# A change to a kernel

A Trainium2 kernel in raw Bass. Each change is traced through the code before it is run; then its result is given, and at the end why.

## The inputs

From the reference program:

~~~python
kernel_name = 'mk_flamingo_gated_d1_seqx_r4_f5d648'
~~~

The reference program's inputs, by name, type and shape:

~~~text
x: float32 [4, 512, 256]
ctx_2048: float32 [4, 512, 512]
g_xattn: float32 [1]
g_ffn: float32 [1]
L0_xattn_w_qkv: float32 [768, 256]
L0_xattn_w_proj: float32 [256, 256]
L0_xattn_b_proj: float32 [256]
L0_ffn_router_w: float32 [256, 8]
L0_ffn_w1: float32 [8, 256, 1024]
L0_ffn_w2: float32 [8, 1024, 256]
L0_ffn_bias: float32 [1, 1, 256]
~~~

## The kernel

This version passes the check below. Parts that the changes do not touch are left out, as marked.

~~~python
from contextlib import ExitStack
import concourse.bass as bass
from concourse import mybir
ALU = mybir.AluOpType
ACT = mybir.ActivationFunctionType
F32 = mybir.dt.float32
F32R = mybir.dt.float32r
BF16 = mybir.dt.bfloat16
U32 = mybir.dt.uint32
I32 = mybir.dt.int32
AX_X = mybir.AxisListType.X
P = 128
B, T, C = 4, 512, 256
H, D = 16, 16
TC = 512
NKEY = TC + T
KT = NKEY // P
QT = T // P
G, HG = 4, 4
NGROUP = B * G
E, F, TOPK = 8, 1024, 2
NTOK = B * T
CAP = NTOK // E
SLOTS = TOPK * CAP
NSLOT = E * SLOTS
ROW = C + TOPK + 1
NPART = 3
PAIRS = [(0, 0), (0, 1), (0, 2), (1, 0), (1, 1), (2, 0)]
KROWS = len(PAIRS) * D
AROWS = KROWS + NPART
EPS = 1e-5
ROOT_SEED = 1597463007.0
NEWTON = 3
NORM_LINKS = 6 + 3 * NEWTON
NOBODY = 1 << 20
DROPPED = 1 << 16
SLOTS_PER_GROUP = 16
STEPS = NGROUP * SLOTS_PER_GROUP
# ... lines 39 to 44 stand in the diff
    behind = 1 <= g <= NGROUP
    if behind and s == 1:
        yield "copy_out", g - 1
    if c < STEPS:
        yield "scores", c
    if 2 <= c <= STEPS and s % 2 == 0:
# ... lines 51 to 69 left out
class Tally:
    def __init__(self):
        self.n, self.reg, self.per = 0, None, 0
    def step(self, m=1):
        self.n += m
    def at(self, d=0):
        return self.n + d if self.reg is None else self.reg * self.per + (self.n + d)
    def begin(self, reg, per):
        self.reg, self.per, self.n0 = reg, per, self.n
    def end(self, turns):
        assert self.n - self.n0 == self.per, (self.n - self.n0, self.per)
        self.n, self.reg = self.n0 + self.per * turns, None
def build(nc, x_in, ctx_kT, ctx_v, g_x, g_f, w_qkvT, w_projT, b_proj, router_w, w1, w2, bias, out):
# ... lines 83 to 87 left out
    def sem(name):
        return stack.enter_context(nc.semaphore(name))
    with stack:
        ident = sb("ident", [P, P], F32)
# ... lines 92 to 96 left out
        gates = sb("gates", [P, 2], F32)
        tanh_g = sb("tanh_g", [P, 2], F32)
        b_row = sb("b_row", [P, C], F32)
        bias_row = sb("bias_row", [P, C], F32)
        x_sb = sb("x_sb", [P, B * QT, C], F32)
# ... lines 102 to 108 left out
        held = sb("held", [P, 2], F32)
        root_t = sb("root_t", [P, QT], F32)
        k6 = sb("k6", [P, H, NKEY], BF16, phase1)
        q6 = sb("q6", [P, H, T], BF16, phase1)
        v_stash = sb("v_stash", [P, 2, B, QT, C], F32, phase1)
        v_ones = sb("v_ones", [P, KT, H, 2 * D], F32, phase1)
# ... lines 115 to 117 left out
        w_p = sb("w_p", [P, 2, C], F32, phase1)
        w_r = sb("w_r", [P, 2, E], F32, phase1)
# ... lines 120 to 124 left out
        neg_parts = sb("neg_parts", [SLOTS_PER_GROUP, NPART, P], BF16, phase1)
# ... lines 126 to 140 left out
        parts = sb("parts", [P, NPART, 4, T], BF16, phase1)
        c_parts = sb("c_parts", [P, NPART, 2, T], BF16, phase1)
        empty = sb("empty", [P, ROW], F32, phase1)
        with ExitStack() as early:
            xn = sb("xn", [P, QT, C], F32, early)
            xnT = sb("xnT", [P, 2, T], F32, early)
            w_qkv = sb("w_qkv", [P, 2, 3 * C], F32, early)
            qk = sb("qk", [P, 4, T], F32, early)
            ctxk = sb("ctxk", [P, 2, T], F32, early)
# ... lines 150 to 159 left out
        w2_p.append([sb(f"w2_{h}1", [P, F // P, C], F32R, phase2) for h in ("hi", "lo")])
        hid = sb("hid", [P, 4, SLOTS], F32, phase2)
        hid_p = [sb(f"hid_{h}", [P, F // P, SLOTS], F32R, phase2) for h in ("hi", "lo")]
        y_sb = [sb(f"y_sb{i}", [P, SLOTS // P, C], F32, phase2) for i in range(2)]
        phase2.close()
        ps = stack.enter_context(nc.psum_tensor("ps", [P, 8, 512], F32))
        q_dram = nc.dram_tensor("q_parts", (B, NPART, C, T), BF16, kind="Internal").ap()
# ... lines 167 to 172 stand in the diff
        consts_done, empty_done, empty_out = sem("consts_done"), sem("empty_done"), sem("empty_out")
# ... lines 174 to 180 stand in the diff
        shift_in = [sem(f"shift_in{g}") for g in range(G)]
        s_ready, max_done = sem("max_scores_ready"), sem("max_done")
        st_ready, exp_done = sem("scores_ready"), sem("exp_done")
        pv_done, o_copied = sem("pv_done"), sem("o_copied")
        v_set = sem("v_set")
        misc_ready, misc_free = sem("misc_ready"), sem("misc_free")
        shift_done = sem("shift_parts_done")
        x1_done, xd_done = sem("x1_done"), sem("xd_done")
        lexp_done, hot_done, slot_done = sem("lexp_done"), sem("hot_done"), sem("slot_done")
        res_done, res_out, scattered = sem("residual_done"), sem("residual_stored"), sem("scattered")
        w_raw_in = [sem(f"w_raw_in{i}") for i in range(2)]
        xe_in = [sem(f"xe_in{i}") for i in range(2)]
        xeT_ready, xeT_done = sem("xeT_ready"), sem("xeT_done")
        w_hi, w1_lo, w2_lo = sem("w_hi"), sem("w1_lo"), sem("w2_lo")
        h_ready, h_out, hid_done = sem("h_ready"), sem("h_out"), sem("hid_done")
        hhi_done, y_ready, y_done = sem("hhi_done"), sem("y_ready"), sem("y_done")
        tok_done, added, rows_added = sem("tok_done"), sem("added"), sem("rows_added")
        xd_free = sem("xd_free")
        def bank(i, n=1):
            return ps[:, i, :] if n == 1 else ps[:, i:i + n, :]
# ... lines 201 to 203 left out
        MISC = bank(7)
        SPE = SLOTS // P
        FT = F // P
        def run_steps(eng, steps, tallies, turn=TURN):
            steps(0, turn)
            with eng.Fori(0, B - 1) as i:
                for t, per in tallies:
                    t.begin(i, per)
                steps(turn, turn + PERIOD, i)
                for t, per in tallies:
                    t.end(B - 1)
            steps(turn + PERIOD * (B - 1), STEPS + PERIOD)
# ... lines 216 to 249 stand in the diff
                sp.dma_start(w2_raw[k][:, :, :], w2[bass.ds(e, 1)].rearrange("a (k p) c -> p (a k) c", p=P)) \
                    .then_inc(w_raw_in[k], 16)
            def load_rows(e, k):
                sp.dma_start(xe[k][:, :, :], slot_dram[bass.ds(e * SLOTS, SLOTS), :]
                             .rearrange("(s p) c -> p s c", p=P)).then_inc(xe_in[k], 16)
            def load_group(b, g):
                for r, (pq, pk) in enumerate(PAIRS):
                    sp.dma_start(q6[r * D:(r + 1) * D, HG * g:HG * (g + 1), :],
                                 q_dram[bass.ds(b, 1), pq, HG * D * g:HG * D * (g + 1), :]
                                 .rearrange("a (h d) t -> d (a h) t", d=D)).then_inc(qk_in[g], 16)
# ... lines 260 to 282 stand in the diff
                        if what == "scores":
                            st.step(2)
                        elif what == "load":
# ... lines 286 to 293 stand in the diff
            sp.wait_ge(pv_done, NGROUP * KT)
            sp.wait_ge(scattered, B * QT * TOPK * 16)
            load_rows(0, 0)
            load_rows(1, 1)
            def reload(n, k):
# ... lines 299 to 301 left out
                sp.wait_ge(y_done, (n + 1) * SPE + 2)
# ... lines 303 to 308 left out
        def _(pool):
            link_n = Tally()
            def link(ins):
                ins.then_inc(chain_p, 1)
                link_n.step()
                pool.wait_ge(chain_p, link_n.at())
# ... lines 315 to 319 left out
            def copy(dst, src):
                names = {2: "p (a) -> p a", 3: "p (a b) -> p a b", 4: "p (a b c) -> p a b c"}[len(src.shape)]
                units = {k: 1 for k in "abc"[:len(src.shape) - 2]}
# ... lines 323 to 327 left out
            pool.sem_inc(cparts_out, 3 * 16)
            pool.sem_inc(xd_free, 1)
            pool.sem_inc(rows_added, 2)
            link(pool.memset(held_p[:, 9:10], 1.0))
            link(pool.memset(ident[:, :], 0.0))
            pool.affine_select(out=ident[:, :], in_=ident[:, :], compare_op=ALU.not_equal, fill=1.0, base=0,
                               pattern=[[-1, P]], channel_multiplier=1).then_inc(consts_done, 1)
# ... lines 335 to 344 left out
            link(pool.memset(empty[:, :], 0.0))
            pool.memset(empty[:, C + TOPK:ROW], float(NOBODY)).then_inc(empty_done, 1)
            def batch(b):
                pool.wait_ge(ctxk_in, (b + 1) * 16)
                pool.wait_ge(cparts_out, (b + 1) * (3 * 16))
                link(copy(c_parts[:, 0], ctxk[:, :, :]))
                link(pool.tensor_tensor(ctxk[:, :, :], ctxk[:, :, :], c_parts[:, 0], ALU.subtract))
# ... lines 352 to 365 stand in the diff
                    ins = copy(
                        v_ones[:, half * QT:(half + 1) * QT, HG * g:HG * (g + 1), 0:D],
# ... lines 368 to 375 stand in the diff
                link(pool.tensor_tensor(neg_m[:, :], neg_m[:, :], neg_parts[:, 0, :], ALU.subtract))
# ... lines 377 to 390 stand in the diff
                    pool.tensor_tensor(lo, raw, hi, ALU.subtract).then_inc(w1_lo, 1)
            def steps(c0, c1, i=0):
                for c in range(c0, c1):
                    for what, n in steps_at(c):
                        if what in SHARED:
                            turn.step()
                        if what == "norm2" and c >= STEPS:
                            cut_w1(0, 0)
                        if what == "values":
                            pv.step()
                        elif what == "set_v":
                            pool.wait_ge(pv_done, pv.at(-1 - 2 * KT))
                            set_v(i + n // G, n % G)
                        elif what == "turn_max":
                            pool.wait_ge(shift_in[(n - 1) % G], (i + ((n - 1) // G + 1)) * (16 * NPART))
# ... lines 406 to 412 stand in the diff
                                for k in range(TOPK):
                                    pool.indirect_dma_start(
                                        out=slot_dram, out_offset=bass.IndirectOffsetOnAxis(
                                            ap=slot_u[:, t, k:k + 1], axis=0),
                                        in_=xd[:, t, :], in_offset=None,
                                        bounds_check=NSLOT - 1, oob_is_err=False).then_inc(scattered, 16)
                            pool.wait_ge(xd_done, rt.at())
                            rows = x_sb[:, bass.ds(i * QT + n * QT, QT), :]
                            pool.tensor_tensor(rows, rows, spread(bias_row, QT), ALU.add).then_inc(res_done, 1)
                            pool.wait_ge(res_done, rt.at())
# ... lines 423 to 425 left out
                            pool.wait_ge(scattered, rt.at() * (QT * TOPK * 16))
                            touch(2).then_inc(xd_free, 1)
            run_steps(pool, steps, [(pv, G * KT), (turn, TURNS), (rt, 1), (link_n, 3 * G + 2)])
            def add_rows(n, k):
                pool.wait_ge(tok_done, n + 1)
                link(touch(8))
                for s in range(SPE):
                    pool.wait_ge(y_done, n * SPE + (s + 3))
# ... lines 434 to 440 left out
            pool.wait_ge(res_out, B * 16)
            with pool.Fori(0, (E - 2) // 2) as j:
# ... lines 443 to 446 left out
                add_rows(j * 2 + 1, 1)
                link_n.end((E - 2) // 2)
            cut_w1(E - 1, 1)
            add_rows(E - 2, 0)
            add_rows(E - 1, 1)
# ... lines 452 to 474 stand in the diff
                act.wait_ge(misc_ready, turn.at())
                return act.activation(dst, src, ACT.Copy, scale=scale).then_inc(misc_free, 1)
            def cut_high(n, k):
                act.wait_ge(w_raw_in[k], (n - k) * 16 + 32)
                for raw, part in ((w1_raw, w1_p), (w2_raw, w2_p)):
                    for hi, src in zip(pieces(part[k][0]), pieces(raw[k])):
                        act.activation(hi, src, ACT.Copy).then_inc(w_hi, 1)
# ... lines 482 to 487 stand in the diff
                        if what == "scores":
                            kt, pair = c % SLOTS_PER_GROUP // 2, c % 2
                            buf = pexp[kt % NP]
                            if pair == 0:
                                kt_n.step()
                                if c >= 2 * NP:
                                    act.wait_ge(pv_done, kt_n.at(-NP))
                            for j in range(2):
                                st.step()
                                act.wait_ge(st_ready, st.at())
                                act.activation(buf[:, 2 * pair + j, :], bank(4 + j), ACT.Exp).then_inc(exp_done, 1)
                        elif what == "copy_out":
                            oc.step()
                            act.wait_ge(pv_done, oc.at() * KT)
                            act.wait_ge(misc_ready, turn.at())
                            act.activation(o_t[:, :], bank(6), ACT.Copy).then_inc(o_copied, 1)
                        elif what == "turn_max":
                            act.wait_ge(shift_done, tmax.at())
# ... lines 506 to 509 left out
                            evict(x1T[:, int(what[-1]), :])
                        elif what in SHARED:
                            turn.step()
                        elif what == "top2":
                            rt.step()
                            act.wait_ge(misc_free, turn.at())
# ... lines 516 to 523 stand in the diff
                for f in range(FT):
                    act.wait_ge(h_ready, n * FT + (f + 1))
                    act.wait_ge(hid_done, n * FT + (f + 1))
                    act.activation(hid[:, f % 4, :], bank(2 + f % 4), ACT.Gelu_apprx_tanh).then_inc(h_out, 1)
                    act.wait_ge(h_out, n * FT + (f + 5))
                    act.activation(hid_p[0][:, f, :], hid[:, f % 4, :], ACT.Copy).then_inc(hhi_done, 1)
# ... lines 530 to 538 left out
        def _(dve):
            link_n = Tally()
            def link(ins):
                ins.then_inc(chain_v, 1)
                link_n.step()
                dve.wait_ge(chain_v, link_n.at())
            def hold():
                dve.tensor_copy(held[:, 0:1], held[:, 1:2]).then_inc(chain_v, 1)
# ... lines 547 to 549 left out
            def layer_norm(dst, b, done):
                hold()
                for t in range(QT):
                    ins = dve.bn_stats(stats[:, t, :], x_row(b, t))
                link(ins)
                hold()
                for t in range(QT):
                    ins = dve.bn_aggr(meanvar[:, t, :], stats[:, t, :])
                link(ins)
                link(dve.tensor_scalar(var[:, :], meanvar[:, :, 1], EPS, None, ALU.add))
                link(dve.tensor_scalar(rstd[:, :].bitcast(I32), var[:, :].bitcast(I32), -0.5, ROOT_SEED,
                                       ALU.mult, ALU.add))
                for _ in range(NEWTON):
                    link(dve.scalar_tensor_tensor(out=root_t[:, :], in0=rstd[:, :], scalar=-0.5, in1=rstd[:, :],
                                                  op0=ALU.mult, op1=ALU.mult))
                    link(dve.tensor_tensor(root_t[:, :], root_t[:, :], var[:, :], ALU.mult))
                    link(dve.scalar_tensor_tensor(out=rstd[:, :], in0=root_t[:, :], scalar=1.5, in1=rstd[:, :],
                                                  op0=ALU.add, op1=ALU.mult))
                for t in range(QT):
# ... lines 569 to 595 stand in the diff
                dve.wait_ge(s_ready, unit.at())
# ... lines 597 to 602 stand in the diff
            def per_row(x, n, shape):
                return x.rearrange("p (q o) -> p q o", o=1).to_broadcast(shape)
            def steps(c0, c1, i=0):
                for c in range(c0, c1):
                    for what, n in steps_at(c):
                        if what == "max":
                            row_max(n)
# ... lines 610 to 637 left out
                        elif what == "top2":
# ... lines 639 to 652 left out
                            for k in range(TOPK):
                                ins = dve.tensor_tensor(
# ... lines 655 to 659 left out
                            dve.tensor_copy(xd[:, :, C + TOPK:ROW].rearrange("p q o -> p (q o)"),
                                            token_no[:, bass.ds((i + n) * QT, QT)]).then_inc(xd_done, 1)
                        elif what == "ranks":
# ... lines 663 to 671 left out
                            dve.wait_ge(misc_free, turn.at())
# ... lines 673 to 678 left out
                        elif what in SHARED:
                            turn.step()
                        if what == "x1_t1" and c >= STEPS:
                            cut_w2(0, 0, 0)
                            cut_w2(0, 0, 1)
            def cut_w2(n, k, j):
# ... lines 685 to 692 stand in the diff
            def cut_rows(n, k):
                for c in range(2):
                    dve.wait_ge(xeT_ready, n * 2 + (c + 1))
                    link(dve.tensor_copy(xeT[0][:, c, :], bank(c)))
                    dve.tensor_tensor(xeT[1][:, c, :], bank(c), xeT[0][:, c, :], ALU.subtract).then_inc(xeT_done, 1)
                dve.wait_ge(rows_added, n + 1)
                dve.tensor_copy(tok_u[k][:, :], xe[k][:, :, ROW - 1]).then_inc(tok_done, 1)
            def results(n, k):
                for s in range(SPE):
                    dve.wait_ge(y_ready, n * SPE + (s + 1))
                    w = C + s * P // CAP
                    dve.tensor_scalar(y_sb[k][:, s, :], bank(6 + s % 2)[:, 0:C], xe[k][:, s, w:w + 1], None,
                                      ALU.mult).then_inc(y_done, 1)
            def hidden(n, k, first=False):
                for f in range(FT):
                    dve.wait_ge(hhi_done, n * FT + (f + 1))
                    dve.tensor_tensor(hid_p[1][:, f, :], hid[:, f % 4, :], hid_p[0][:, f, :], ALU.subtract) \
                        .then_inc(hid_done, 1)
# ... lines 711 to 718 left out
            with dve.Fori(0, (E - 2) // 2) as j:
                link_n.begin(j, 4)
                expert(j * 2 + 1, 1)
                expert(j * 2 + 2, 0)
                link_n.end((E - 2) // 2)
            expert(E - 1, 1)
            results(E - 1, 1)
        @block.tensor
# ... lines 727 to 755 stand in the diff
                head, qt = g % G * HG + j // QT, j % QT
                if j == 0:
                    pe.wait_ge(qk_in[g % G], (i + (g // G + 1)) * (2 * 16 * len(PAIRS)))
                if u >= 2:
                    pe.wait_ge(max_done, unit.at(-1))
                for half in range(2):
                    mm = pe.matmul(bank(2 * (u % 2) + half), q6[0:KROWS, head, qt * P:(qt + 1) * P],
                                   k6[0:KROWS, head, half * 512:(half + 1) * 512], start=True, stop=True)
                mm.then_inc(s_ready, 1)
                unit.step()
            def take_turn(u=None):
                if u is None:
                    pe.wait_ge(misc_free, turn.at())
                turn.step()
            def turn_max(g, first=False):
                pe.wait_ge(max_done, group_units(g))
                take_turn(0 if first else None)
                pe.transpose(MISC[0:SLOTS_PER_GROUP, 0:P], mx[:, g % 2, :], ident[:, :]).then_inc(misc_ready, 1)
            tm = Tally()
# ... lines 775 to 780 stand in the diff
                    for what, n in steps_at(c):
                        if what == "max":
                            max_scores(n, i)
                        elif what == "scores":
                            g, kt, pair = c // SLOTS_PER_GROUP, s // 2, s % 2
                            if s == 0:
                                pe.wait_ge(shift_in[g % G], (i + (g // G + 1)) * (16 * NPART))
                            for j in range(2):
                                head = g % G * HG + 2 * pair + j
                                if c >= 1:
                                    pe.wait_ge(exp_done, st.at(-1))
# ... lines 792 to 794 left out
                        elif what == "values":
                            g = (c - 1) // SLOTS_PER_GROUP
                            if n == 0:
                                group.step()
                                pe.wait_ge(v_set, group.at())
                                if c >= SLOTS_PER_GROUP:
                                    pe.wait_ge(o_copied, group.at(-1))
                            pv.step()
                            pe.wait_ge(exp_done, pv.at() * HG)
                            for j in range(HG):
                                mm = pe.matmul(bank(6)[j * 2 * D:(j + 1) * 2 * D, :],
# ... lines 806 to 808 left out
                        elif what == "turn_out":
                            pe.wait_ge(o_copied, group.at(to_out(c)))
                            take_turn()
                            for q in range(QT):
                                mm = pe.transpose(MISC[:, q * P:(q + 1) * P], o_t[:, q * P:(q + 1) * P], ident[:, :])
# ... lines 814 to 816 left out
                        elif what in ("attn_t0", "attn_t1", "x1_t0", "x1_t1"):
# ... lines 818 to 824 left out
                            for q in range(QT):
                                mm = pe.transpose(MISC[:, q * P:(q + 1) * P], src[:, q, k * P:(k + 1) * P], ident[:, :])
                            mm.then_inc(misc_ready, 1)
                        elif what in ("proj0", "proj1"):
# ... lines 829 to 831 left out
                            for t in range(2):
                                for k in range(2):
                                    mm = pe.matmul(MISC[:, t * C:(t + 1) * C],
                                                   o_natT[:, k, (2 * j + t) * P:(2 * j + t + 1) * P], w_p[:, k, :],
                                                   start=(k == 0), stop=(k == 1))
                            mm.then_inc(misc_ready, 1)
                        elif what == "router":
                            take_turn()
                            for t in range(QT):
                                for k in range(2):
                                    mm = pe.matmul(MISC[:, t * E:(t + 1) * E], x1T[:, k, t * P:(t + 1) * P],
                                                   w_r[:, k, :], start=(k == 0), stop=(k == 1))
                            mm.then_inc(misc_ready, 1)
                        elif what == "ranks":
                            take_turn()
                            pe.wait_ge(hot_done, rt.at())
                            n16 = TOPK * E
                            for t in range(QT):
                                dst = MISC[:, t * n16:(t + 1) * n16]
                                pe.matmul(dst, below[:, :], hot[:, t, :], start=True, stop=False)
                                for before in range(t):
                                    pe.matmul(dst, ones[:, :], hot[:, before, :], start=False, stop=False)
                                mm = pe.matmul(dst, ones[:, :], carry[:, :], start=False, stop=True)
# ... lines 855 to 865 stand in the diff
                pe.wait_ge(xe_in[k], (n - k) * 8 + 16)
                for c in range(2):
                    for s in range(SPE):
                        mm = pe.transpose(bank(c)[:, s * P:(s + 1) * P], xe[k][:, s, c * P:(c + 1) * P], ident[:, :])
                    mm.then_inc(xeT_ready, 1)
            PASSES = [(0, 0), (0, 1), (1, 0)]
            def hidden(n, k):
                pe.wait_ge(w1_lo, n * 2 + 2)
                pe.wait_ge(xeT_done, (n + 1) * 2)
                for f in range(FT):
                    pe.wait_ge(h_out, n * FT + (f + 1))
                    terms = [(c, a, b) for c in range(2) for a, b in PASSES]
                    for c, a, b in terms:
                        mm = pe.matmul(bank(2 + f % 4), w1_p[k][a][:, c, f * P:(f + 1) * P], xeT[b][:, c, :],
                                       start=(c, a, b) == terms[0], stop=(c, a, b) == terms[-1])
                    mm.then_inc(h_ready, 1)
            def results(n, k):
                pe.wait_ge(w2_lo, n * 2 + 2)
                for s in range(SPE):
                    pe.wait_ge(y_done, n * SPE + (s + 1))
                    terms = [(f, a, b) for f in range(FT) for a, b in PASSES]
                    for f, a, b in terms:
                        if s == 0 and (a, b) == PASSES[0]:
                            pe.wait_ge(hid_done, n * FT + (f + 5))
                        mm = pe.matmul(bank(6 + s % 2)[:, 0:C], hid_p[a][:, f, s * P:(s + 1) * P], w2_p[k][b][:, f, :],
# ... lines 891 to 934 left out
~~~

## The check

Each version is built for the chip and then run in the instruction-level simulator with its race detector on. The run must end, and the outputs must be finite and agree with the reference within bounds. A version can fail by a data race, a semaphore race, a deadlock, NaN or inf, wrong values, a read of memory that it has not written, or a refusal by the build. The simulator fills memory that was never written with NaN and refuses most reads of bytes that still belong to an earlier tile. The race detector takes semaphore waits and drains, with what follows from them, as order. Queue order serves between TensorE's matmuls and transposes, except in the row-tile case below; on another engine it does not order a compute instruction's write after an earlier compute instruction's read, whatever the distance. It also counts as data races, when nothing orders them, two engines on one PSUM bank and 32-partition quadrant, reads included; two matmuls from different row tiles of one tiling mode into one bank and quadrant; and two Pool instructions in which different Q7 cores both read or both write the same 16 partitions, the cores being counted from each operand's start partition. A wait on an engine's compute instruction covers its earlier compute instructions. Most reads of SBUF or PSUM bytes last written under another tensor's name are refused, padding included.

## Change 1, to the kernel above

~~~diff
--- before.py
+++ after.py
@@ -39,6 +39,7 @@
 PERIOD = G * SLOTS_PER_GROUP
 LEAD = 24
 TURN = PERIOD - LEAD
+UNITS_AFTER = {B - 2: (2, 2, 2, 2, 2), B - 1: (2, 2, 2, 4, 4)}
 NP = 4
 def steps_at(c):
     s, p, g = c % SLOTS_PER_GROUP, c % PERIOD, c // SLOTS_PER_GROUP
@@ -167,6 +168,7 @@
         k_dram = nc.dram_tensor("k_parts", (B, NPART, C, NKEY), BF16, kind="Internal").ap()
         slot_dram = nc.dram_tensor("slot_rows", (NSLOT, ROW), F32, kind="Internal").ap()
         chain_v, chain_p = sem("chain_v"), sem("chain_p")
+        x0_in = sem("x0_loaded")
         consts_in, x_in_s, w_in, vctx_in, ctxk_in = (sem(n) for n in (
             "consts_in", "x_loaded", "w_loaded", "vctx_loaded", "ctxk_loaded"))
         gate_in, gates_done = sem("gates_loaded"), sem("gates_done")
@@ -174,7 +176,7 @@
         xn_done, xnT_ready, xnT_done = sem("xn_done"), sem("xnT_ready"), sem("xnT_done")
         qkv_ready, qkv_out = sem("qkv_ready"), sem("qkv_out")
         parts_done, cparts_done = sem("parts_done"), sem("cparts_done")
-        parts_out, cparts_out = sem("parts_stored"), sem("cparts_stored")
+        parts_out, cparts_out = [sem("q_parts_stored"), sem("k_parts_stored")], sem("cparts_stored")
         xb_done = sem("xb_done")
         one_row, k_ones = sem("one_row"), sem("k_ones")
         qk_in = [sem(f"qk_loaded{g}") for g in range(G)]
@@ -216,34 +218,41 @@
         block = stack.enter_context(nc.Block())
         @block.sync
         def _(sp):
-            sp.sem_inc(parts_out, 6 * 16)
-            sp.dma_start(gates[:, 0:1], g_x.broadcast_to([P, 1])).then_inc(gate_in, 16)
-            sp.dma_start(gates[:, 1:2], g_f.broadcast_to([P, 1])).then_inc(gate_in, 16)
-            sp.dma_start(x_sb[:, :, :], x_in.rearrange("(t p) c -> p t c", p=P)).then_inc(x_in_s, 16)
-            sp.dma_start(w_qkv[:, :, :], w_qkvT.rearrange("(k p) n -> p k n", p=P)).then_inc(w_in, 16)
-            sp.dma_start(b_row[:, :], b_proj.broadcast_to([P, C])).then_inc(consts_in, 16)
-            sp.dma_start(bias_row[:, :], bias.broadcast_to([P, C])).then_inc(consts_in, 16)
-            sp.dma_start(w_p[:, :, :], w_projT.rearrange("(k p) n -> p k n", p=P)).then_inc(consts_in, 16)
-            sp.dma_start(w_r[:, :, :], router_w.rearrange("(k p) n -> p k n", p=P)).then_inc(consts_in, 16)
-            sp.dma_start(v_stash[:, 0, :, :, :].rearrange("p b t c -> p (b t) c"),
-                         ctx_v.rearrange("b (t p) c -> p (b t) c", p=P)).then_inc(vctx_in, 16)
-            sp.wait_ge(one_row, 1)
-            sp.dma_start(k6[KROWS:AROWS, 1:H, :], k6[KROWS:AROWS, 0:1, :].to_broadcast([NPART, H - 1, NKEY])) \
-                .then_inc(k_ones, 16)
-            with sp.Fori(0, B) as b:
+            st, shifts = Tally(), Tally()
+            def load_ctxk(b):
                 sp.wait_ge(cparts_done, b + 1)
-                sp.dma_start(ctxk[:, :, :], ctx_kT[bass.ds(b, 1)].rearrange("a (m p) t -> p (a m) t", p=P)) \
-                    .then_inc(ctxk_in, 16)
+                sp.dma_start(ctxk[:, :, :], ctx_kT[b].rearrange("(m p) t -> p m t", p=P)).then_inc(ctxk_in, 16)
+            def store_parts(b):
                 sp.wait_ge(cparts_done, b + 2)
                 for i in range(NPART):
-                    sp.dma_start(k_dram[bass.ds(b, 1), i, :, 0:TC].rearrange("a (m p) t -> p (a m) t", p=P),
+                    sp.dma_start(k_dram[b, i, :, 0:TC].rearrange("(m p) t -> p m t", p=P),
                                  c_parts[:, i, :, :]).then_inc(cparts_out, 16)
-                sp.wait_ge(parts_done, b + 2)
+                if b + 1 < B:
+                    load_ctxk(b + 1)
+                sp.wait_ge(parts_done, 2 * b + 3)
                 for i in range(NPART):
-                    sp.dma_start(q_dram[bass.ds(b, 1), i].rearrange("a (m p) t -> p (a m) t", p=P),
-                                 parts[:, i, 0:2, :]).then_inc(parts_out, 16)
-                    sp.dma_start(k_dram[bass.ds(b, 1), i, :, TC:NKEY].rearrange("a (m p) t -> p (a m) t", p=P),
-                                 parts[:, i, 2:4, :]).then_inc(parts_out, 16)
+                    sp.dma_start(q_dram[b, i].rearrange("(m p) t -> p m t", p=P),
+                                 parts[:, i, 0:2, :]).then_inc(parts_out[0], 16)
+                sp.wait_ge(parts_done, 2 * b + 4)
+                for i in range(NPART):
+                    sp.dma_start(k_dram[b, i, :, TC:NKEY].rearrange("(m p) t -> p m t", p=P),
+                                 parts[:, i, 2:4, :]).then_inc(parts_out[1], 16)
+            def wait_stored(b):
+                for half in range(2):
+                    sp.wait_ge(parts_out[half], 3 * 16 * (b + 2))
+                sp.wait_ge(cparts_out, 3 * 16 * (b + 2))
+            def fill_slots(half):
+                n = NSLOT // P // 2
+                sp.wait_ge(empty_done, 1)
+                sp.dma_start(slot_dram.rearrange("(n p) c -> p n c", p=P)[:, half * n:(half + 1) * n, :],
+                             empty[:, :].rearrange("p (o c) -> p o c", o=1).to_broadcast([P, n, ROW])) \
+                    .then_inc(empty_out, 16)
+            def shift_rows(g):
+                sp.wait_ge(shift_done, shifts.at())
+                for i in range(NPART):
+                    sp.dma_start(q6[KROWS + i:KROWS + i + 1, HG * g:HG * (g + 1), :]
+                                 .rearrange("o h (q t) -> o (h q) t", t=P),
+                                 neg_parts[:, i, :]).then_inc(shift_in[g], 16)
             def load_weights(e, k):
                 sp.dma_start(w1_raw[k][:, :, :], w1[bass.ds(e, 1)].rearrange("a (k p) f -> p (a k) f", p=P)) \
                     .then_inc(w_raw_in[k], 16)
@@ -260,23 +269,38 @@
                     sp.dma_start(k6[r * D:(r + 1) * D, HG * g:HG * (g + 1), :],
                                  k_dram[bass.ds(b, 1), pk, HG * D * g:HG * D * (g + 1), :]
                                  .rearrange("a (h d) t -> d (a h) t", d=D)).then_inc(qk_in[g], 16)
-            sp.wait_ge(parts_out, 6 * 16 * (B + 1))
-            sp.wait_ge(cparts_out, 3 * 16 * (B + 1))
-            for g in range(G):
-                load_group(0, g)
-            sp.wait_ge(empty_done, 1)
-            sp.dma_start(slot_dram.rearrange("(n p) c -> p n c", p=P),
-                         empty[:, :].rearrange("p (o c) -> p o c", o=1).to_broadcast([P, NSLOT // P, ROW])) \
-                .then_inc(empty_out, 16)
+            for half in range(2):
+                sp.sem_inc(parts_out[half], 3 * 16)
+            sp.dma_start(x_sb[:, 0:QT, :], x_in[0:T, :].rearrange("(t p) c -> p t c", p=P)).then_inc(x0_in, 16)
+            sp.dma_start(w_qkv[:, :, :], w_qkvT.rearrange("(k p) n -> p k n", p=P)).then_inc(w_in, 16)
+            load_ctxk(0)
+            sp.dma_start(gates[:, 0:1], g_x.broadcast_to([P, 1])).then_inc(gate_in, 16)
+            sp.dma_start(gates[:, 1:2], g_f.broadcast_to([P, 1])).then_inc(gate_in, 16)
+            sp.dma_start(x_sb[:, QT:, :], x_in[T:, :].rearrange("(t p) c -> p t c", p=P)).then_inc(x_in_s, 16)
+            sp.wait_ge(one_row, 1)
+            sp.dma_start(k6[KROWS:AROWS, 1:H, :], k6[KROWS:AROWS, 0:1, :].to_broadcast([NPART, H - 1, NKEY])) \
+                .then_inc(k_ones, 16)
+            sp.dma_start(b_row[:, :], b_proj.broadcast_to([P, C])).then_inc(consts_in, 16)
+            sp.dma_start(bias_row[:, :], bias.broadcast_to([P, C])).then_inc(consts_in, 16)
+            sp.dma_start(w_p[:, :, :], w_projT.rearrange("(k p) n -> p k n", p=P)).then_inc(consts_in, 16)
+            sp.dma_start(w_r[:, :, :], router_w.rearrange("(k p) n -> p k n", p=P)).then_inc(consts_in, 16)
+            sp.dma_start(v_stash[:, 0, :, :, :].rearrange("p b t c -> p (b t) c"),
+                         ctx_v.rearrange("b (t p) c -> p (b t) c", p=P)).then_inc(vctx_in, 16)
+            store_parts(0)
+            wait_stored(0)
+            load_group(0, 0)
+            fill_slots(0)
+            store_parts(1)
+            load_group(0, 1)
+            fill_slots(1)
             load_weights(0, 0)
-            st, shifts = Tally(), Tally()
-            def shift_rows(g):
-                shifts.step()
-                sp.wait_ge(shift_done, shifts.at())
-                for i in range(NPART):
-                    sp.dma_start(q6[KROWS + i:KROWS + i + 1, HG * g:HG * (g + 1), :]
-                                 .rearrange("o h (q t) -> o (h q) t", t=P),
-                                 neg_parts[:, i, :]).then_inc(shift_in[g], 16)
+            store_parts(2)
+            load_group(0, 2)
+            load_group(0, 3)
+            shifts.step()
+            shift_rows(0)
+            store_parts(3)
+            wait_stored(B - 1)
             def steps(c0, c1, i=0):
                 for c in range(c0, c1):
                     for what, n in steps_at(c):
@@ -286,8 +310,8 @@
                             sp.wait_ge(st_ready, st.at(-4))
                             load_group(i + n // G, n % G)
                         elif what == "turn_max":
+                            shifts.step()
                             shift_rows(n % G)
-            shift_rows(0)
             run_steps(sp, steps, [(st, 2 * PERIOD), (shifts, G)], turn=2)
             sp.wait_ge(st_ready, 2 * STEPS)
             load_weights(1, 1)
@@ -352,14 +376,6 @@
                 link(copy(c_parts[:, 1], ctxk[:, :, :]))
                 pool.tensor_tensor(c_parts[:, 2], ctxk[:, :, :], c_parts[:, 1], ALU.subtract) \
                     .then_inc(cparts_done, 1)
-            with pool.Fori(0, B - 1) as b:
-                link_n.begin(b, 3)
-                batch(b)
-                link_n.end(B - 1)
-            batch(B - 1)
-            pool.memset(v_ones[:, :, :, D:2 * D], 1.0).then_inc(consts_done, 1)
-            pool.wait_ge(vctx_in, 16)
-            pool.wait_ge(qkv_out, 6 * (B + 1))
             pv, turn, rt = Tally(), Tally(), Tally()
             def set_v(b, g):
                 for half in range(2):
@@ -368,8 +384,6 @@
                         v_stash[:, half, bass.ds(b, 1), :, HG * D * g:HG * D * (g + 1)]
                         .rearrange("p o t (h d) -> p (o t) h d", d=D))
                 ins.then_inc(v_set, 1)
-            for g in range(G):
-                set_v(0, g)
             def cut_max():
                 pool.wait_ge(misc_free, turn.at())
                 link(copy(neg_parts[:, 0, :], neg_m[:, :]))
@@ -377,14 +391,25 @@
                 link(copy(neg_parts[:, 1, :], neg_m[:, :]))
                 pool.tensor_tensor(neg_parts[:, 2, :], neg_m[:, :], neg_parts[:, 1, :], ALU.subtract) \
                     .then_inc(shift_done, 1)
-            turn.step()
-            cut_max()
+            with pool.Fori(0, B - 1) as b:
+                link_n.begin(b, 3)
+                batch(b)
+                link_n.end(B - 1)
+            pool.memset(v_ones[:, :, :, D:2 * D], 1.0).then_inc(consts_done, 1)
+            pool.wait_ge(vctx_in, 16)
+            pool.wait_ge(qkv_out, 6 + 2)
+            for g in range(G):
+                set_v(0, g)
+            batch(B - 1)
             pool.wait_ge(gates_done, 1)
             pool.wait_ge(consts_in, 4 * 16)
             pool.tensor_scalar(bias_row[:, :], bias_row[:, :], tanh_g[:, 1:2], None, ALU.mult)
             link(pool.tensor_scalar(b_row[:, :], b_row[:, :], tanh_g[:, 0:1], None, ALU.mult))
             pool.wait_ge(xn_done, B)
             pool.tensor_tensor(x_sb[:, :, :], x_sb[:, :, :], spread(b_row, B * QT), ALU.add).then_inc(xb_done, 1)
+            pool.wait_ge(qkv_out, 6 * B + 2)
+            turn.step()
+            cut_max()
             def cut_w1(n, k):
                 for j, (lo, raw, hi) in enumerate(zip(pieces(w1_p[k][1]), pieces(w1_raw[k]), pieces(w1_p[k][0]))):
                     pool.wait_ge(w_hi, n * 4 + (j + 1))
@@ -406,7 +431,7 @@
                             cut_max()
                         elif what == "scatter":
                             rt.step()
-                            pool.wait_ge(empty_out, 16)
+                            pool.wait_ge(empty_out, 2 * 16)
                             pool.wait_ge(slot_done, rt.at())
                             hold(0)
                             for t in range(QT):
@@ -452,23 +477,9 @@
         @block.scalar
         def _(act):
             act.sem_inc(qkv_out, 6)
-            act.sem_inc(xnT_done, 2)
             act.sem_inc(h_out, 4)
             act.wait_ge(gate_in, 32)
             act.activation(tanh_g[:, :], gates[:, :], ACT.Tanh).then_inc(gates_done, 1)
-            with act.Fori(0, B) as b:
-                for k in range(2):
-                    act.wait_ge(xnT_ready, b * 2 + (k + 1))
-                    act.activation(xnT[:, k, :], bank(k), ACT.Copy).then_inc(xnT_done, 1)
-                act.wait_ge(parts_done, b + 1)
-                for m in range(4):
-                    act.wait_ge(qkv_ready, b * 6 + (m + 1))
-                    act.activation(qk[:, m, :], bank(2 + m), ACT.Copy, scale=D ** -0.5 if m < 2 else 1.0) \
-                        .then_inc(qkv_out, 1)
-                for j in range(2):
-                    act.wait_ge(qkv_ready, b * 6 + (5 + j))
-                    act.activation(v_stash[:, 1, bass.ds(b, 1), 2 * j:2 * j + 2, :].rearrange("p o t c -> p (o t c)"),
-                                   bank(6 + j), ACT.Copy).then_inc(qkv_out, 1)
             st, kt_n, turn, oc, rt, tmax = (Tally() for _ in range(6))
             def evict(dst, scale=1.0, src=MISC):
                 turn.step()
@@ -482,6 +493,27 @@
             def turn_max():
                 tmax.step()
                 evict(neg_m[:, :], -1.0, MISC[0:SLOTS_PER_GROUP, 0:P])
+            def project(b, last=False):
+                for k in range(2):
+                    act.wait_ge(xnT_ready, b * 2 + (k + 1))
+                    act.activation(xnT[:, k, :], bank(6 + k), ACT.Copy).then_inc(xnT_done, 1)
+                for j in range(2):
+                    act.wait_ge(qkv_ready, b * 6 + (j + 1))
+                    act.activation(v_stash[:, 1, bass.ds(b, 1), 2 * j:2 * j + 2, :].rearrange("p o t c -> p (o t c)"),
+                                   bank(6 + j), ACT.Copy).then_inc(qkv_out, 1)
+                for m in range(4):
+                    if m % 2 == 0:
+                        act.wait_ge(parts_done, b * 2 + (m // 2 + 1))
+                        act.wait_ge(parts_out[m // 2], (b + 1) * (3 * 16))
+                    act.wait_ge(qkv_ready, b * 6 + (m + 3))
+                    scale = D ** -0.5 if m < 2 else 1.0
+                    act.activation(qk[:, m, :], bank(4 + m % 2), ACT.Copy, scale=scale)
+                    act.activation(parts[:, 0, m, :], bank(4 + m % 2), ACT.Copy, scale=scale).then_inc(qkv_out, 1)
+                    if last and m == 2:
+                        turn_max()
+            with act.Fori(0, B - 1) as b:
+                project(b)
+            project(B - 1, last=True)
             def steps(c0, c1, i=0):
                 for c in range(c0, c1):
                     for what, n in steps_at(c):
@@ -516,8 +548,7 @@
                             act.activation(lexp[:, :, :], lshift[:, :, :], ACT.Exp).then_inc(lexp_done, 1)
                         if what == "proj0" and c >= STEPS:
                             cut_high(0, 0)
-            turn_max()
-            act.wait_ge(parts_done, B + 1)
+            act.wait_ge(parts_done, 2 * B + 2)
             act.wait_ge(cparts_done, B + 1)
             run_steps(act, steps, [(st, 2 * PERIOD), (kt_n, G * KT), (turn, TURNS), (oc, G), (rt, 1), (tmax, G)])
             def hidden(n):
@@ -569,27 +600,12 @@
                     ins = dve.tensor_scalar(dst[:, t, 0:C], x_row(b, t), meanvar[:, t, 0:1],
                                             rstd[:, t:t + 1], ALU.subtract, ALU.mult)
                 ins.then_inc(done, 1)
-            def cut(b):
-                dve.wait_ge(qkv_out, b * 6 + 10)
-                dve.wait_ge(parts_out, (b + 1) * (6 * 16))
-                link(dve.tensor_copy(parts[:, 0], qk[:, :, :]))
-                link(dve.tensor_tensor(qk[:, :, :], qk[:, :, :], parts[:, 0], ALU.subtract))
-                link(dve.tensor_copy(parts[:, 1], qk[:, :, :]))
-                dve.tensor_tensor(parts[:, 2], qk[:, :, :], parts[:, 1], ALU.subtract).then_inc(parts_done, 1)
-            dve.sem_inc(parts_done, 1)
-            dve.sem_inc(hid_done, 4)
-            dve.sem_inc(y_done, 2)
-            dve.memset(k6[KROWS:P, 0:1, :], 1.0).then_inc(one_row, 1)
-            link(dve.memset(held[:, :], 0.0))
-            dve.wait_ge(x_in_s, 16)
-            layer_norm(xn, 0, xn_done)
-            with dve.Fori(0, B - 1) as b:
-                link_n.begin(b, NORM_LINKS + 3)
-                dve.wait_ge(xnT_ready, (b + 1) * 2)
-                layer_norm(xn, b + 1, xn_done)
-                cut(b)
-                link_n.end(B - 1)
-            cut(B - 1)
+            def cut(b, half):
+                dve.wait_ge(qkv_out, b * 6 + (10 + 2 * half))
+                x, part = qk[:, 2 * half:2 * half + 2, :], parts[:, :, 2 * half:2 * half + 2, :]
+                link(dve.tensor_tensor(x, x, part[:, 0], ALU.subtract))
+                link(dve.tensor_copy(part[:, 1], x))
+                dve.tensor_tensor(part[:, 2], x, part[:, 1], ALU.subtract).then_inc(parts_done, 1)
             unit, turn, rt = Tally(), Tally(), Tally()
             def row_max(u):
                 unit.step()
@@ -597,6 +613,31 @@
                 group, j = u // SLOTS_PER_GROUP, u % SLOTS_PER_GROUP
                 dve.reduce_max(mx[:, group % 2, j:j + 1], bank(2 * (u % 2), 2).rearrange("p a t -> p (a t)"),
                                AX_X).then_inc(max_done, 1)
+            def next_batch(b):
+                dve.wait_ge(xnT_ready, (b + 1) * 2)
+                layer_norm(xn, b + 1, xn_done)
+            dve.sem_inc(parts_done, 2)
+            dve.sem_inc(hid_done, 4)
+            dve.sem_inc(y_done, 2)
+            dve.memset(k6[KROWS:P, 0:1, :], 1.0).then_inc(one_row, 1)
+            link(dve.memset(held[:, :], 0.0))
+            dve.wait_ge(x0_in, 16)
+            layer_norm(xn, 0, xn_done)
+            dve.wait_ge(x_in_s, 16)
+            with dve.Fori(0, B - 2) as b:
+                link_n.begin(b, NORM_LINKS + 4)
+                next_batch(b)
+                cut(b, 0)
+                cut(b, 1)
+                link_n.end(B - 2)
+            for b, counts in UNITS_AFTER.items():
+                if b + 1 < B:
+                    next_batch(b)
+                for point, count in enumerate(counts):
+                    for _ in range(count):
+                        row_max(unit.n)
+                    if point in (2, 4):
+                        cut(b, point // 2 - 1)
             def wait_turn():
                 turn.step()
                 dve.wait_ge(misc_ready, turn.at())
@@ -685,8 +726,6 @@
                 dve.wait_ge(w_hi, n * 4 + (j + 3))
                 dve.tensor_tensor(pieces(w2_p[k][1])[j], pieces(w2_raw[k])[j], pieces(w2_p[k][0])[j],
                                   ALU.subtract).then_inc(w2_lo, 1)
-            for u in range(LEAD):
-                row_max(u)
             turn.step()
             run_steps(dve, steps, [(unit, PERIOD), (turn, TURNS), (rt, 1),
                                    (link_n, G + NORM_LINKS + 1 + 8 + 4)])
@@ -727,29 +766,6 @@
         def _(pe):
             pe.wait_ge(w_in, 16)
             pe.wait_ge(consts_done, 1)
-            with pe.Fori(0, B) as b:
-                pe.wait_ge(xn_done, b + 1)
-                for k in range(2):
-                    pe.wait_ge(xnT_done, b * 2 + (k + 1))
-                    for t in range(QT):
-                        mm = pe.transpose(bank(k)[:, t * P:(t + 1) * P], xn[:, t, k * P:(k + 1) * P], ident[:, :])
-                    mm.then_inc(xnT_ready, 1)
-                pe.wait_ge(xnT_done, b * 2 + 4)
-                for m in range(4):
-                    pe.wait_ge(qkv_out, b * 6 + (m + 1))
-                    for k in range(2):
-                        mm = pe.matmul(bank(2 + m), w_qkv[:, k, m * P:(m + 1) * P], xnT[:, k, :],
-                                       start=(k == 0), stop=(k == 1))
-                    mm.then_inc(qkv_ready, 1)
-                for j in range(2):
-                    pe.wait_ge(qkv_out, b * 6 + (5 + j))
-                    for t in range(2):
-                        for k in range(2):
-                            mm = pe.matmul(bank(6 + j)[:, t * C:(t + 1) * C],
-                                           xnT[:, k, (2 * j + t) * P:(2 * j + t + 1) * P], w_qkv[:, k, 2 * C:3 * C],
-                                           start=(k == 0), stop=(k == 1))
-                    mm.then_inc(qkv_ready, 1)
-            pe.wait_ge(qkv_out, 6 * (B + 1))
             unit, st, pv, turn, group, rt = (Tally() for _ in range(6))
             def max_scores(u, i=0):
                 g, j = u // SLOTS_PER_GROUP, u % SLOTS_PER_GROUP
@@ -775,6 +791,41 @@
             def group_units(g):
                 tm.step()
                 return tm.at() * SLOTS_PER_GROUP
+            def project(b, counts=()):
+                def units(point):
+                    if counts:
+                        for _ in range(counts[point]):
+                            max_scores(unit.n)
+                pe.wait_ge(xn_done, b + 1)
+                pe.wait_ge(qkv_out, b * 6 + 2)
+                for k in range(2):
+                    for t in range(QT):
+                        mm = pe.transpose(bank(6 + k)[:, t * P:(t + 1) * P], xn[:, t, k * P:(k + 1) * P], ident[:, :])
+                    mm.then_inc(xnT_ready, 1)
+                pe.wait_ge(xnT_done, b * 2 + 2)
+                for j in range(2):
+                    for t in range(2):
+                        for k in range(2):
+                            mm = pe.matmul(bank(6 + j)[:, t * C:(t + 1) * C],
+                                           xnT[:, k, (2 * j + t) * P:(2 * j + t + 1) * P], w_qkv[:, k, 2 * C:3 * C],
+                                           start=(k == 0), stop=(k == 1))
+                    mm.then_inc(qkv_ready, 1)
+                units(0)
+                for m in range(4):
+                    pe.wait_ge(qkv_out, b * 6 + (5 + m + 2 * (m // 2)))
+                    for k in range(2):
+                        mm = pe.matmul(bank(4 + m % 2), w_qkv[:, k, m * P:(m + 1) * P], xnT[:, k, :],
+                                       start=(k == 0), stop=(k == 1))
+                    mm.then_inc(qkv_ready, 1)
+                    units(m + 1)
+                    if m == 2 and len(counts) and b == B - 1:
+                        turn_max(0, first=True)
+            with pe.Fori(0, B - 2) as b:
+                project(b)
+            pe.wait_ge(k_ones, 16)
+            for b, counts in UNITS_AFTER.items():
+                project(b, counts)
+            pe.wait_ge(qkv_out, 6 * (B + 1))
             def steps(c0, c1, i=0):
                 for c in range(c0, c1):
                     s = c % SLOTS_PER_GROUP
@@ -855,11 +906,6 @@
                             mm.then_inc(misc_ready, 1)
             def to_out(c):
                 return -1 if c < STEPS else 0
-            pe.wait_ge(k_ones, 16)
-            for u in range(LEAD):
-                max_scores(u)
-                if u == SLOTS_PER_GROUP + 2:
-                    turn_max(0, first=True)
             run_steps(pe, steps, [(unit, PERIOD), (st, 2 * PERIOD), (pv, G * KT), (turn, TURNS), (group, G),
                                   (rt, 1), (tm, G)])
             def rows(n, k):
~~~

### Trace

1. The hunks in order.
- `UNITS_AFTER` gives counts for batches 2 and 3: 10 and 14 units.
- New semaphore `x0_in`; `parts_out` becomes a pair (q, k).
- SP: new helpers, with stores, loads, slot fills and weights interleaved per batch.
- SP `turn_max`: `shifts.step()` leaves `shift_rows`.
- Pool: `set_v(0,g)` moves before the last `batch`, and the first `cut_max` moves later.
- Scatter waits for `empty_out` 32.
- ACT: `project` uses banks 4-7, writes `qk` and `parts[:,0]`, and runs `turn_max` inside the last batch. Its final `parts_done` wait is 2B+2.
- DVE: `cut` is split in halves, with 24 `row_max` calls interleaved.
- PE: `project` interleaves score units in banks 0-3; the old loop and the LEAD loop go.

2. Do the `qkv_out` thresholds free the right banks? ACT starts it at 6 and each batch adds v0, v1, m0, m1, m2, m3. The transposes into banks 6 and 7 wait `b * 6 + 2`: batch 0 has 6; batch 1 needs 8, which is both v evictions of batch 0; batch 3 needs 20 = 6+12+2. The m matmuls wait `5 + m + 2 * (m // 2)` = 5, 6, 9, 10 over 6b. At b=1, 11 is m2 of batch 0 (bank 4) and 12 is m3 (bank 5); 15 and 16 are m0 and m1 of batch 1. Every bank is evicted before its next writer.

3. Is `xnT` safe with the seed `sem_inc(xnT_done, 2)` gone? PE now waits `b * 2 + 2`, which is 2 for batch 0 and 8 for batch 3: exactly both copies. The overwrite waits `xnT_ready`, raised by transposes behind the previous batch's matmuls on PE. Matmuls complete in program order, as the Trainium skill's TensorE page states. `qkv_ready` runs v0, v1, m0..m3; ACT waits `j + 1` and `m + 3`, the same order.

4. `qk` and `parts`: DVE seeds `parts_done` with 2 and raises it once per half. ACT at m=0 waits 2b+1, the cut of half 0 in batch b-1; at m=2 it waits 2b+2. `parts_out[half]` is seeded with 48 and waited at `(b + 1) * 48`, so b=3 needs 192: three stores. Because each half has its own semaphore, no increment of the other half can fill the count. The second activation carries `qkv_out` and covers the `qk` write before it. `cut` waits 6b+10 (after m1) and 6b+12 (after m3). DVE's overwrite of parts 1 and 2 follows the stores through ACT's wait. The scaled bf16 write equals the old copy: 0.25 is exact, and one fp32-to-bf16 rounding remains. ScalarE may read PSUM and write bf16 to SBUF.

5. Can a semaphore wait be met by other increments? Store b=0 of half 0 is issued only after cut(0,0), hence after ACT's wait for 48. `store_parts` waits 2b+3 and 2b+4: 3, 4 first and 9, 10 last, and the total is 2+8=10. `wait_stored(0)` needs 96 on all three with no later store issued; `wait_stored(3)` needs 240 = 48·5. `cparts_done` needs a seed of 1, which stands in unprinted lines; the old loop used the same b+1 and b+2. `load_ctxk(b+1)` repeats the b+2 wait, so Pool has finished with `ctxk`.

6. Link counts. The printed `cut` has two `link` calls, so two cuts give 4, matching `NORM_LINKS + 4`. `layer_norm` gives 6+9. Pool's batch keeps 3. The static tail after the DVE loop only adds to `n`. No assertion fires.

7. Do the units pair up? PE: batch 2 issues 0..9, batch 3 issues 10..23. DVE: batch 2 does points 0-2 (units 0..5), cut(2,0), 6..9, cut(2,1); batch 3 does 10..15, cut(3,0), 16..19, 20..23, cut(3,1). The total is 24 = LEAD. `unit.n` is evaluated before `row_max` steps, and PE steps at the end, so the two agree.

8. Is there a cycle? PE unit u needs `max_done` u-1. In batch 2, unit 7 after m=2 needs 6, which DVE gave before cut(2,0). Unit 8 needs 7, behind cut(2,0), whose `qkv_out` 22 comes from m1, already issued. Units 10 and 11 need 9 and 10, given before cut(2,1). In batch 3, unit 16 needs `qk_in[1]`, loaded after `store_parts(1)`. Units 18 and 19 need 17 and 18, behind cut(3,0), which waits 28, m1 of batch 3, already issued. PE's `turn_max` then needs 16.

9. ACT's `turn_max` comes after m=2, where PE issues its transpose, so `misc_ready` 1 arrives before m=3 is needed. Pool: batch(3) needs `ctxk_in` 64 and `cparts_out` 192, both issued inside `store_parts(2)`; `qkv_out` 26 is the v evictions of batch 3; then `cut_max` waits `misc_free` 1. SP sits at `shift_rows(0)` meanwhile, with `store_parts(3)` behind it. Does anything before `shift_done` need that store? ACT's m=0 and m=2 of batch 3 need only 192, from `store_parts(2)`. The chain closes without a cycle.

10. Bank 7 for `turn_max`: PE's m=2 in batch 3 waited 27, past both v evictions, so the old contents are out. Scores later use banks 4 and 5, after `pe.wait_ge(qkv_out, 6 * (B + 1))` = 30, m3's eviction.

11. Loads: `load_group(0, 0)` follows `wait_stored(0)`; the later groups read the same batch-0 DRAM. Stores of batches 1-3 hit other rows. `shift_rows` writes q6 partitions 96-98, while the score units read `0:KROWS`, which ends at 95. `x_sb` loads: layer norm 0 waits `x0_in`, the rest `x_in_s`; Pool's add waits `xn_done` 4.

12. Pool's early `set_v`: `qkv_out` 8 is both v evictions of batch 0, and `vctx_in` covers the context half. `v_set` keeps its order. `fill_slots` is two transfers of 16 of the 32 row blocks, and scatter waits 32.

13. Does early reuse of SBUF bite? `load_weights(0, 0)` now runs while `xn` and `qk` live. `w1_raw[0]` serves later experts as well, so it must outlive `phase1`; a slot over `early` inside `phase1` is not consistent with that. The places of `mx` and `neg_m` are in lines left out; `neg_parts` is printed ahead of `early`. ACT still waits `parts_done` 10 and `cparts_done` before its first `pexp` write.

14. New operands: `ctx_kT[b]` with an integer index gives a 2-D view made into `p m t`, three dims, matching the SBUF side. `part[:, 0]` and `x` are both [P, 2, T]. The helpers stand before their first calls.

15. Weighing: no fault found. The riskiest new access is ACT's write of `parts[:, 0, m, :]` while stores are in flight, closed by `act.wait_ge(parts_out[m // 2], (b + 1) * (3 * 16))`. Remaining doubt rests on the unseen placement of `mx` and `neg_m`. The forecast is a pass.

Verdict before the run: it passes the check (chance of passing: 85 in 100).

### Result

The version passed the check.

## Why change 1 passed

A near version failed with a semaphore race:

~~~text
SemaphoreRace: Activation (I-1042) waits for semaphore $120 parts_stored >= 144, which can be met by SP (I-74) (incremented it to 112), SP (I-75) (incremented it to 128), SP (I-76) (incremented it to 144) and also by SP (I-78) (incremented it to 160), SP (I-79) (incremented it to 176), SP (I-80) (incremented it to 192): on hardware the wait may pass after either.
~~~

From that version to this one:

~~~diff
--- before.py
+++ after.py
@@ -177,5 +177,5 @@
         qkv_ready, qkv_out = sem("qkv_ready"), sem("qkv_out")
         parts_done, cparts_done = sem("parts_done"), sem("cparts_done")
-        parts_out, cparts_out = sem("parts_stored"), sem("cparts_stored")
+        parts_out, cparts_out = [sem("q_parts_stored"), sem("k_parts_stored")], sem("cparts_stored")
         xb_done = sem("xb_done")
         one_row, k_ones = sem("one_row"), sem("k_ones")
@@ -233,11 +233,12 @@
                 for i in range(NPART):
                     sp.dma_start(q_dram[b, i].rearrange("(m p) t -> p m t", p=P),
-                                 parts[:, i, 0:2, :]).then_inc(parts_out, 16)
+                                 parts[:, i, 0:2, :]).then_inc(parts_out[0], 16)
                 sp.wait_ge(parts_done, 2 * b + 4)
                 for i in range(NPART):
                     sp.dma_start(k_dram[b, i, :, TC:NKEY].rearrange("(m p) t -> p m t", p=P),
-                                 parts[:, i, 2:4, :]).then_inc(parts_out, 16)
+                                 parts[:, i, 2:4, :]).then_inc(parts_out[1], 16)
             def wait_stored(b):
-                sp.wait_ge(parts_out, 6 * 16 * (b + 2))
+                for half in range(2):
+                    sp.wait_ge(parts_out[half], 3 * 16 * (b + 2))
                 sp.wait_ge(cparts_out, 3 * 16 * (b + 2))
             def fill_slots(half):
@@ -269,5 +270,6 @@
                                  k_dram[bass.ds(b, 1), pk, HG * D * g:HG * D * (g + 1), :]
                                  .rearrange("a (h d) t -> d (a h) t", d=D)).then_inc(qk_in[g], 16)
-            sp.sem_inc(parts_out, 6 * 16)
+            for half in range(2):
+                sp.sem_inc(parts_out[half], 3 * 16)
             sp.dma_start(x_sb[:, 0:QT, :], x_in[0:T, :].rearrange("(t p) c -> p t c", p=P)).then_inc(x0_in, 16)
             sp.dma_start(w_qkv[:, :, :], w_qkvT.rearrange("(k p) n -> p k n", p=P)).then_inc(w_in, 16)
@@ -503,5 +505,5 @@
                     if m % 2 == 0:
                         act.wait_ge(parts_done, b * 2 + (m // 2 + 1))
-                        act.wait_ge(parts_out, b * (6 * 16) + 3 * 16 * (m // 2 + 1))
+                        act.wait_ge(parts_out[m // 2], (b + 1) * (3 * 16))
                     act.wait_ge(qkv_ready, b * 6 + (m + 3))
                     scale = D ** -0.5 if m < 2 else 1.0
~~~

The easiest place to break is the new ACT write `parts[:, 0, m, :]` while SP's stores of the previous batch still read `parts`. One counter per half keeps it right: `act.wait_ge(parts_out[m // 2], (b + 1) * (3 * 16))`. At b=1 each half needs 96, the seed of 48 plus its own three stores of batch 0. The next q store waits `parts_done` 5, the cut that follows ACT's writes behind that very wait, so no other increment can meet it.

The near version had one counter, seeded 96, and waited `b * (6 * 16) + 3 * 16 * (m // 2 + 1)`. At b=1, m=0 that is 144, the three q stores. SP issues the k stores once `parts_done` reaches 4, without waiting for the q stores to land. The message names exactly this: I-74 to I-76 reach 144, and I-78 to I-80 raise the count on to 192, so either set can meet the wait.

The rule comes from the message and from the Trainium skill's DMA page: when DMAs in flight share a semaphore, a later one's increments can fill an earlier one's count. On a chip ACT could then overwrite bytes a q store is still reading (not run).

The trace in hindsight. Step 4 decided it: "each half has its own semaphore, no increment of the other half can fill the count", with 48 seeded and 192 = 48 + 3·48 needed at b=3. Step 5 adds that a store follows the cut behind ACT's wait. Recounted: `qkv_out` 8, 11, 12, 22, 26, 27, 28, 30, units 0 to 23 and the row blocks 16 of 32 hold. Step 13 rested on left-out allocations of `w1_raw`, `mx` and `neg_m`; step 5 on the unprinted seed of `cparts_done`. The pass settles both doubts for the simulator.

To carry over. When a change splits a stored buffer into halves that are freed separately, check that no increment of the other half's DMAs can fill the count of a wait for one half's DMAs in their place; here one semaphore for each half sees to that.
